# A change to a kernel

A Trainium2 kernel in raw Bass. Each change is traced through the code before it is run; then its result is given, and at the end why.

## The inputs

From the reference program:

~~~python
kernel_name = 'mk_adaln_d1_jaxref_r4_10b095'
~~~

The reference program's inputs, by name, type and shape:

~~~text
L0_attn_x: float32 [8, 1024, 512]
L0_attn_w_q: float32 [512, 512]
L0_attn_b_q: float32 [512]
L0_attn_w_k: float32 [512, 512]
L0_attn_b_k: float32 [512]
L0_attn_w_v: float32 [512, 512]
L0_attn_b_v: float32 [512]
L0_attn_w_o: float32 [512, 512]
L0_attn_b_o: float32 [512]
L0_ffn_gate_w: float32 [32, 512]
L0_ffn_bias_corr: float32 [32]
L0_ffn_up_w: float32 [32, 256, 512]
L0_ffn_down_w: float32 [32, 512, 256]
L0_ffn_shared_up_w: float32 [1024, 512]
L0_ffn_shared_down_w: float32 [512, 1024]
L0_c: float32 [8, 512]
L0_wmod: float32 [512, 3072]
~~~

## The kernel

This version passes the check below. Parts that the changes do not touch are left out, as marked.

~~~python
import numpy as np
import concourse.bass as bass
from concourse import mybir
from contextlib import ExitStack
FP32 = mybir.dt.float32
F32R = mybir.dt.float32r
BF16 = mybir.dt.bfloat16
I32 = mybir.dt.int32
U32 = mybir.dt.uint32
ALU = mybir.AluOpType
ACT = mybir.ActivationFunctionType
AX = mybir.AxisListType
P = 128
NB, S, D = 8, 1024, 512
T = NB * S
DK = D // P
# ... lines 17 to 19 left out
UNIT = 512
UT = UNIT // P
HALVES = S // UNIT
NE, NGR, EPG = 32, 8, 4
TOPG, TOPK = 4, 4
HID, HS, CAP = 256, 1024, 256
# ... lines 26 to 29 left out
SLOTS = NE * CAP
M_SA, M_CA, M_GA, M_SB, M_CB, M_GB = range(6)
def raw(ap):
    return ap.bitcast(FP32)
class Chain:
    def __init__(self, eng, sem, base):
        self.eng, self.sem, self.base, self.n = eng, sem, base, 0
# ... lines 37 to 39 left out
    def wait(self):
        self.sem.wait(self.eng, self.base + self.n)
class Sem:
    def __init__(self, sem, credit):
        self.sem, self.credit = sem, credit
    def wait(self, eng, value):
        low = value if isinstance(value, int) else value.min_val
        if isinstance(value, int) and value <= 0:
            return
        assert isinstance(value, int) or low + self.credit > 0, (self.sem, low)
        eng.wait_ge(self.sem, value + self.credit)
def hold(eng, sem, value, mark):
    sem.wait(eng, value)
    eng.sem_inc(mark.sem, 1)
class Scope:
    def __init__(self, nc, ctx, prefix, credit=16):
        self.nc, self.ctx, self.prefix, self.credit, self.all = nc, ctx, prefix, credit, []
    def sb(self, name, shape, dt):
        return self.ctx.enter_context(self.nc.sbuf_tensor(self.prefix + name, shape, dt))
    def ps(self, name, shape=(P, 512), dt=FP32):
        return self.ctx.enter_context(self.nc.psum_tensor(self.prefix + name, list(shape), dt))
    def sem(self, name, credit=None):
        sem = Sem(self.ctx.enter_context(self.nc.semaphore(self.prefix + name)),
                  self.credit if credit is None else credit)
        self.all.append(sem)
        return sem
    def sems(self, name, n, credit=None):
        return [self.sem(f"{name}{i}", credit) for i in range(n)]
    def give_credit(self, eng):
        for sem in self.all:
# ... lines 70 to 94 left out
def stage_modulation(nc, cT, wmod, mod_dram, h2_dram, info_dram, out):
    with ExitStack() as ctx:
# ... lines 97 to 104 left out
        ps = [s.ps(f"ps{j}", (NB, D)) for j in range(6)]
        SP_TILES = SLOTS // P
        zero = s.sb("zero", [P, D], FP32)
        pad_i = s.sb("pad_i", [P, SP_TILES], I32)
        info = s.sb("info", [P, SP_TILES, 2], FP32)
        pool_own, info_done = s.sem("pool_own"), s.sem("info")
# ... lines 111 to 178 left out
def stage_qkv(nc, x, wqkvT, bqk, bv, mod_dram, qk_dram, v_dram):
    with ExitStack() as ctx:
# ... lines 181 to 190 left out
        ident = s.sb("ident", [P, P], FP32)
# ... lines 192 to 200 left out
        ps_t = [s.ps(f"ps_t{n}") for n in range(2)]
        ps_m = [s.ps(f"ps_m{n}") for n in range(BANKS)]
        w_loaded, w_hi_done, w_lo_done = s.sem("w_loaded"), s.sem("w_hi_done"), s.sem("w_lo_done")
        consts, pool_own, dve_own = s.sem("consts"), s.sem("pool_own"), s.sem("dve_own")
        x_in, mod_in = s.sems("x_in", 2), s.sem("mod_in")
        var_done, std_done, norm_done, h_done = s.sem("var"), s.sem("std"), s.sem("norm"), s.sem("h")
        mul_done = s.sem("mul")
        tr_done, hi_done, lo_done = s.sem("tr"), s.sem("hi"), s.sem("lo")
# ... lines 209 to 214 left out
        def steps(eng, body):
            with eng.Fori(0, LAST) as b:
                for half in range(HALVES):
                    body(b, half, True)
            for half in range(HALVES):
                body(LAST, half, half + 1 < HALVES)
        @block.sync
        def _(sp):
# ... lines 223 to 238 left out
            def body(b, half, more):
                u = b * HALVES + half
                if more or half == 0:
                    if not isinstance(b, int) or b < LAST:
                        tr_done.wait(sp, DK * (u + 1))
                        load_x(b + 1, half)
                        if half == 0:
                            h_done.wait(sp, UT * (u + 2))
                            load_mod(b + 1)
                for n in range(NQK):
                    elo_done.wait(sp, NQK * u + n + 1)
                    which, g = (QHI, n) if n < NG else (KHI, n - NG)
                    for part, tile in ((0, out_hi), (1, out_lo)):
                        dst = qk_dram[which + part, bass.ds(b * NG + g, 1), :, half * UNIT:(half + 1) * UNIT]
                        sp.dma_start(dst.rearrange("o p t -> (o p) t"), raw(tile[n % RING][:, :])).then_inc(qk_out[n % RING].sem, 16)
                for t in range(UT):
                    ev_done.wait(sp, UT * u + t + 1)
                    tok = half * UNIT + t * P
                    dst = v_dram[bass.ds(b * NG, NG), tok:tok + P, :]
                    sp.dma_start(dst.rearrange("g t j -> t g j"),
                                 out_v[t][:, :].rearrange("p (g j) -> p g j", g=NG)).then_inc(v_out[t].sem, 16)
# ... lines 260 to 277 left out
            def body(b, half, more):
                if more:
                    u = b * HALVES + half
                    modulate(u + 1, 1 - half, b + half)
# ... lines 282 to 292 left out
            def body(b, half, more):
                u = b * HALVES + half
                mm_done.wait(act, NM * (u - 1))
                for k in range(DK):
                    tr_done.wait(act, DK * u + k + 1)
                    act.activation(hT_hi[half][:, k, :], ps_t[k % 2][:, :], ACT.Copy).then_inc(hi_done.sem, 1)
                if more:
                    root(u + 1)
                for n in range(NQK):
                    mm_done.wait(act, NM * u + n + 1)
                    use = (NQK // RING) * u + n // RING
                    qk_out[n % RING].wait(act, 32 * use)
                    act.activation(out_hi[n % RING][:, :], ps_m[n % BANKS][:, :], ACT.Identity,
                                   bias=bqk_sb[:, n:n + 1]).then_inc(ehi_done.sem, 1)
# ... lines 307 to 330 left out
            def body(b, half, more):
                u = b * HALVES + half
                for k in range(DK):
                    hi_done.wait(dve, DK * u + k + 1)
                    dve.tensor_tensor(hT_lo[half][:, k, :], ps_t[k % 2][:, :], raw(hT_hi[half][:, k, :]),
                                      ALU.subtract).then_inc(lo_done.sem, 1)
                if more:
                    layernorm(u + 1, 1 - half, b + half)
                for n in range(NQK):
                    ehi_done.wait(dve, NQK * u + n + 1)
                    dve.scalar_tensor_tensor(out_lo[n % RING][:, :], ps_m[n % BANKS][:, :], bqk_sb[:, n:n + 1],
                                             raw(out_hi[n % RING][:, :]), op0=ALU.add, op1=ALU.subtract).then_inc(elo_done.sem, 1)
                for t in range(UT):
                    mm_done.wait(dve, NM * u + NQK + t + 1)
                    v_out[t].wait(dve, 16 * u)
                    dve.tensor_tensor(out_v[t][:, :], ps_m[(NQK + t) % BANKS][:, :], bv_sb[:, :], ALU.add).then_inc(ev_done.sem, 1)
# ... lines 347 to 381 left out
def stage_attention(nc, qk_dram, v_dram, o_dram):
# ... lines 383 to 389 left out
    with ExitStack() as ctx:
# ... lines 391 to 404 left out
        ident = s.sb("ident", [P, P], FP32)
# ... lines 406 to 410 left out
        ps_o, ps_sum = s.ps("ps_o"), s.ps("ps_sum")
        q_in, v_in, m_in = s.sems("q_in", SLOT), s.sems("v_in", SLOT), s.sems("m_in", SLOT)
        pool_own, consts, ln_done, rec_done, mark = (s.sem(n) for n in ("pool_own", "consts", "ln", "rec", "mark"))
# ... lines 414 to 421 left out
        HT = UNIT // P
# ... lines 423 to 434 left out
        class Group:
            def __init__(self, g, slot, use):
                self.g, self.slot, self.use = g, slot, use
            def ahead(self, n):
                slot = self.slot + n
                return Group(self.g + n, slot % SLOT, self.use + slot // SLOT)
        def steps(step):
            LOOPS = (GROUPS - 3) // SLOT - 1
            def run(eng):
                first = Group(0, 0, 0)
                step(first, None)
                step(first.ahead(1), first)
                with eng.Fori(0, LOOPS) as i:
                    for j in range(SLOT):
                        prev = Group(i * SLOT, 0, i).ahead(j + 1)
                        step(prev.ahead(1), prev)
                for g in range(LOOPS * SLOT + 1, GROUPS):
                    prev = first.ahead(g)
                    step(prev.ahead(1) if g + 1 < GROUPS else None, prev)
            return run
# ... lines 455 to 459 left out
        def _(sp):
            s.give_credit(sp)
            def load(G):
                for tile, parts in ((qs, (QHI, QHI, QLO)), (ks, (KHI, KLO, KHI))):
                    for r, part in enumerate(parts):
                        src = qk_dram[part, bass.ds(G.g, 1), :, :].rearrange("o (h d) t -> d (o h) t", d=HD)
                        sp.dma_start(raw(tile[G.slot][r * HD:(r + 1) * HD, :, :]), src).then_inc(q_in[G.slot].sem, 16)
                src = v_dram[bass.ds(G.g, 1), :, :].rearrange("o (k p) j -> p (o k) j", p=P)
                sp.dma_start(vs[G.slot][:, :, :], src).then_inc(v_in[G.slot].sem, 16)
# ... lines 469 to 497 left out
        def _(pool):
# ... lines 499 to 504 left out
            pool.affine_select(out=mask_q[:, :], in_=mask_q[:, :], compare_op=ALU.is_ge, fill=MASKED, base=0,
                               pattern=[[-1, P]], channel_multiplier=1).then_inc(pool_own.sem, 1)
            pool.affine_select(out=mask_k[:, :], in_=mask_k[:, :], compare_op=ALU.is_ge, fill=MASKED, base=0,
                               pattern=[[1, P]], channel_multiplier=-1).then_inc(pool_own.sem, 1)
# ... lines 509 to 536 left out
        def _(act):
# ... lines 538 to 548 left out
            def step(cur, prev):
# ... lines 550 to 557 left out
                for c, (qh, kt) in enumerate(chunks):
                    col = max(kt * P - qh * UNIT, 0)
# ... lines 560 to 609 left out
        def _(pe):
            consts.wait(pe, 1)
            def step(cur, prev):
# ... lines 613 to 624 left out
                def accumulate(c, acc, lhs):
                    qh, kt = chunks[c]
                    col = max(kt * P - qh * UNIT, 0)
# ... lines 628 to 651 left out
                for c, (qh, kt) in enumerate(chunks):
                    col = max(kt * P - qh * UNIT, 0)
# ... lines 654 to 679 left out
def stage_project_route_shared(nc, x, o_dram, mod_dram, woT, bo, gateT, bias, upT, downT, h2_dram, info_dram, out):
    UP = HS // P
    RING = 4
    with ExitStack() as ctx:
        s = Scope(nc, ctx, "ffn_")
        wo_hi, wo_lo = s.sb("wo_hi", [P, DK, D], F32R), s.sb("wo_lo", [P, DK, D], F32R)
        up_hi, up_lo = s.sb("up_hi", [P, DK, HS], F32R), s.sb("up_lo", [P, DK, HS], F32R)
        dn_hi, dn_lo = s.sb("dn_hi", [P, UP, D], F32R), s.sb("dn_lo", [P, UP, D], F32R)
# ... lines 688 to 692 left out
        a_hi, a_lo = s.sb("a_hi", [P, UP, UNIT], F32R), s.sb("a_lo", [P, UP, UNIT], F32R)
        relu = [s.sb(f"relu{i}", [P, UNIT], FP32) for i in range(2)]
        att = s.sb("att", [P, D], FP32)
        mod = s.sb("mod", [P, 3, D], FP32)
        gb = s.sb("gb", [P, D], FP32)
        bo_sb = s.sb("bo", [P, D], FP32)
        bias_sb = s.sb("bias", [P, NE], FP32)
        ident = s.sb("ident", [P, P], FP32)
        before = s.sb("before", [P, P], BF16)
# ... lines 702 to 710 left out
        earlier_i, earlier = s.sb("earlier_i", [P, NGR, NGR], I32), s.sb("earlier", [P, NGR, NGR], FP32)
# ... lines 712 to 714 left out
        iota_i, iota = s.sb("iota_i", [P, NE], I32), s.sb("iota", [P, NE], FP32)
        onehot, picked = s.sb("onehot", [P, UT, TOPK, NE], FP32), s.sb("picked", [P, UT, TOPK, NE], FP32)
        weight, den = s.sb("weight", [P, UT, TOPK], FP32), s.sb("den", [P, UT], FP32)
# ... lines 718 to 720 left out
        tok_i, tok = s.sb("tok_i", [P, UT], I32), s.sb("tok", [P, UT], FP32)
        slot = [s.sb(f"slot{p}", [P, UT * TOPK], I32) for p in range(2)]
        info = [s.sb(f"info{p}", [P, UT * TOPK, 2], FP32) for p in range(2)]
        ps_t = [s.ps(f"ps_t{n}") for n in range(2)]
        ps_m = [s.ps(f"ps_m{n}") for n in range(RING)]
        ps_g, ps_pos = s.ps("ps_g"), s.ps("ps_pos")
        wraw = (h2, x_sb[1])
        w_in, w_hi_done, w_lo_done = s.sems("w_in", 2), s.sem("w_hi"), s.sem("w_lo")
        consts, pool_own, iotas, mark = s.sem("consts"), s.sem("pool_own"), s.sem("iotas"), s.sem("mark")
        o_in, x_in, mod_in, gb_in = s.sem("o_in"), s.sems("x_in", 2), s.sem("mod_in"), s.sem("gb_in")
        dve_own, var_done, std_done, norm_done = s.sem("dve_own"), s.sem("var"), s.sem("std"), s.sem("norm")
        mul_done, h_done = s.sem("mul"), s.sem("h")
        tr_done, hi_done, lo_done = s.sem("tr"), s.sem("hi"), s.sem("lo")
        gate_done, score_done, sel_done, pos_done = s.sem("gate"), s.sem("score"), s.sem("sel"), s.sem("pos")
        up_done, relu_done = s.sem("up"), s.sem("relu")
        sq_done, ahi_done, alo_done = s.sem("sq"), s.sem("ahi"), s.sem("alo")
        proj_done, att_done = s.sem("proj"), s.sem("att")
        down_done, fin_done, out_done = s.sem("down"), s.sem("fin"), s.sem("out")
        slot_done, slot_free = s.sem("slot"), s.sem("slot_free")
# ... lines 740 to 742 left out
        def steps(eng, body):
            with eng.Fori(0, LAST) as b:
                for half in range(HALVES):
                    body(b, half, True)
            for half in range(HALVES):
                body(LAST, half, half + 1 < HALVES)
# ... lines 749 to 821 left out
        def _(pool):
# ... lines 823 to 826 left out
            pool.affine_select(out=before[:, :], in_=before[:, :], compare_op=ALU.is_gt, fill=0.0, base=0,
                               pattern=[[1, P]], channel_multiplier=-1).then_inc(pool_own.sem, 1)
# ... lines 829 to 840 left out
            def body(b, half, more):
                u = b * HALVES + half
                if more:
                    modulate(*((b, 1) if half == 0 else (b + 1, 0)))
                hold(pool, slot_done, u + 1, mark)
                for j in range(UT * TOPK):
                    pool.indirect_dma_start(
                        info_dram[:, :], bass.IndirectOffsetOnAxis(slot[half][:, j:j + 1].bitcast(U32), 0),
                        info[half][:, j, :], None, bounds_check=SLOTS - 1, oob_is_err=False).then_inc(scattered[half].sem, 16)
            steps(pool, body)
        @block.scalar
        def _(act):
# ... lines 853 to 859 left out
            def body(b, half, more):
                u = b * HALVES + half
                up_done.wait(act, UP * u)
                for k in range(DK):
                    tr_done.wait(act, DK * u + k + 1)
                    act.activation(hT_hi[:, k, :], ps_t[k % 2][:, :], ACT.Copy).then_inc(hi_done.sem, 1)
                down_done.wait(act, UT * u)
                def high(n):
                    sq_done.wait(act, UP * u + n + 1)
                    act.activation(a_hi[:, n, :], relu[n % 2][:, :], ACT.Copy).then_inc(ahi_done.sem, 1)
                for n in range(UP):
                    up_done.wait(act, UP * u + n + 1)
                    alo_done.wait(act, UP * u + n - 1)
                    act.activation(relu[n % 2][:, :], ps_m[n % RING][:, :], ACT.Relu).then_inc(relu_done.sem, 1)
                    if n:
                        high(n - 1)
                high(UP - 1)
                if more:
                    root(u + 1)
                gate_done.wait(act, u + 1)
                act.activation(score[:, :, :].rearrange("p t e -> p (t e)"), ps_g[:, 0:UT * NE], ACT.Sigmoid).then_inc(score_done.sem, 1)
            steps(act, body)
        @block.vector
        def _(dve):
# ... lines 884 to 889 left out
            for n in range(NW):
                w_hi_done.wait(dve, n + 1)
                dve.tensor_tensor(pieces[n][2], raw_piece(n), raw(pieces[n][1]), ALU.subtract).then_inc(w_lo_done.sem, 1)
            consts.wait(dve, 32)
            LINKS = 2 * UT + 1 + STAT_LINKS + ROOT_LINKS
            def attend(b, half):
# ... lines 896 to 898 left out
                x_in[half].wait(dve, 16 * (b + 1))
                mod_in.wait(dve, 48 * (b + 1))
                for t in range(UT):
                    proj_done.wait(dve, UT * u + t + 1)
                    dve.tensor_tensor(att[:, :], ps_m[t % RING][:, :], bo_sb[:, :], ALU.add).then_inc(att_done.sem, 1)
# ... lines 904 to 916 left out
                tr_done.wait(dve, DK * u)
                h2_out.wait(dve, 16 * u)
                for t in range(UT):
                    dve.tensor_scalar(h2[:, t, :], xs[:, t, :], mv[:, t, 0:1], rstd[:, t:t + 1],
                                      ALU.subtract, ALU.mult).then_inc(norm_done.sem, 1)
            def groups(t):
                return t.rearrange("p (t g) -> p t g", t=UT)
            def choose(u):
                score_done.wait(dve, u + 1)
                dve.tensor_tensor(biased[:, :, :], score[:, :, :], bias_sb[:, :].unsqueeze(1).broadcast_to([P, UT, NE]), ALU.add)
                dve.drain()
# ... lines 928 to 930 left out
                dve.drain()
# ... lines 932 to 935 left out
                dve.drain()
                dve.tensor_tensor(second, second, third, ALU.max)
                dve.drain()
                dve.tensor_tensor(best, best, second, ALU.add)
                dve.drain()
# ... lines 941 to 945 left out
                dve.drain()
                dve.tensor_tensor(four(ties), four(ties), earlier[:, :, :].unsqueeze(1).broadcast_to([P, UT, NGR, NGR]), ALU.mult)
                dve.drain()
                dve.tensor_tensor(ahead[:, :, :], ahead[:, :, :], ties[:, :, :], ALU.add)
                dve.drain()
                dve.tensor_reduce(grp[:, 2, :], ahead[:, :, :], axis=AX.X, op=ALU.add)
                dve.memset(masked[:, :, :], 0.0)
                dve.drain()
                dve.tensor_single_scalar(chosen[:, :], grp[:, 2, :], float(TOPG), op=ALU.is_lt)
                dve.drain()
                dve.copy_predicated(masked[:, :, :].rearrange("p t (g r) -> p (t g) r", r=EPG),
                                    chosen[:, :].unsqueeze(2).broadcast_to([P, UG, EPG]), pairs)
                dve.drain()
                for t in range(UT):
                    dve.max(top[:, t, :], masked[:, t, :])
                dve.drain()
                for t in range(UT):
                    dve.max_index(top_idx[:, t, :], top[:, t, :], masked[:, t, :])
                dve.drain()
                dve.tensor_copy(expert[:, :, :], top_idx[:, :, 0:TOPK])
                dve.drain()
# ... lines 967 to 970 left out
                dve.drain()
                with nc.allow_low_precision("0 or 1"):
                    dve.tensor_reduce(sel[:, :, :], onehot[:, :, :, :].rearrange("p t k e -> p t e k"), axis=AX.X, op=ALU.add).then_inc(sel_done.sem, 1)
                dve.tensor_tensor(picked[:, :, :, :], onehot[:, :, :, :], score[:, :, :].unsqueeze(2).broadcast_to([P, UT, TOPK, NE]), ALU.mult)
                dve.drain()
                dve.tensor_reduce(weight[:, :, :], picked[:, :, :, :], axis=AX.X, op=ALU.add)
                dve.drain()
                dve.tensor_reduce(den[:, :], weight[:, :, :], axis=AX.X, op=ALU.add)
                dve.drain()
                dve.tensor_scalar_add(den[:, :], den[:, :], 1e-20)
                dve.drain()
                dve.reciprocal(den[:, :], den[:, :])
                dve.drain()
                dve.tensor_scalar_mul(den[:, :], den[:, :], ROUTE_SCALE)
            def give_slots(u, b, half):
# ... lines 986 to 992 left out
                dve.tensor_reduce(sel_sum[:, :], sel[:, :, :].rearrange("p t e -> p e t"), axis=AX.X, op=ALU.add)
                dve.drain()
                dve.tensor_tensor(sel_acc[:, :], sel_acc[:, :], sel_sum[:, :], ALU.add)
                dve.tensor_reduce(place[:, :, :], picked[:, :, :, :], axis=AX.X, op=ALU.add)
                dve.tensor_scalar_add(tok[:, :], tok[:, :], float(UNIT))
                dve.drain()
                dve.tensor_scalar(over[:, :, :], place[:, :, :], float(CAP), float(SLOTS), ALU.is_ge, ALU.mult)
                dve.scalar_tensor_tensor(place[:, :, :], expert[:, :, :], float(CAP), place[:, :, :], op0=ALU.mult, op1=ALU.add)
                dve.drain()
                dve.tensor_tensor(slot[half][:, :].rearrange("p (t k) -> p t k", t=UT), place[:, :, :], over[:, :, :], ALU.add).then_inc(slot_done.sem, 1)
            attend(0, 0)
            def body(b, half, more):
                u = b * HALVES + half
                for k in range(DK):
                    hi_done.wait(dve, DK * u + k + 1)
                    dve.tensor_tensor(hT_lo[:, k, :], ps_t[k % 2][:, :], raw(hT_hi[:, k, :]), ALU.subtract).then_inc(lo_done.sem, 1)
                def low(n):
                    ahi_done.wait(dve, UP * u + n + 1)
                    dve.tensor_tensor(a_lo[:, n, :], relu[n % 2][:, :], raw(a_hi[:, n, :]), ALU.subtract).then_inc(alo_done.sem, 1)
                for n in range(UP):
                    relu_done.wait(dve, UP * u + n + 1)
                    dve.tensor_tensor(relu[n % 2][:, :], relu[n % 2][:, :], relu[n % 2][:, :], ALU.mult).then_inc(sq_done.sem, 1)
# ... lines 1015 to 1017 left out
                if more:
# ... lines 1019 to 1021 left out
                for t in range(UT):
# ... lines 1023 to 1025 left out
                    dve.tensor_tensor(att[:, :], ps_m[t % RING][:, :], gb[:, :], ALU.mult).then_inc(fin_done.sem, 1)
                    fin_done.wait(dve, UT * u + t + 1)
                    dve.tensor_tensor(x_sb[half][:, t, :], x_sb[half][:, t, :], att[:, :], ALU.add).then_inc(out_done.sem, 1)
                give_slots(u, b, half)
            steps(dve, body)
        @block.tensor
        def _(pe):
            THREE = ((0, 0), (0, 1), (1, 0))
            def exact(bank, pairs):
                for i, (a, c) in enumerate(pairs):
                    for j, (m, n) in enumerate(THREE):
                        last = pe.matmul(bank, a[m], c[n], start=i + j == 0, stop=i + 1 == len(pairs) and j == 2)
                return last
            def project(b, half, free):
                u = b * HALVES + half
                o_in.wait(pe, 32 * (u + 1))
                for t in range(UT):
                    free(t)
                    cols = slice(t * P, (t + 1) * P)
                    exact(ps_m[t % RING][:, :], [((o_hi[:, g, cols], o_lo[:, g, cols]), (wo_hi[:, g, :], wo_lo[:, g, :]))
                                                 for g in range(NG)]).then_inc(proj_done.sem, 1)
            pool_own.wait(pe, 5)
# ... lines 1048 to 1050 left out
            def body(b, half, more):
                u = b * HALVES + half
                h_done.wait(pe, UT * (u + 1))
                for k in range(DK):
                    lo_done.wait(pe, DK * u + k - 1)
                    for t in range(UT):
                        last = pe.transpose(ps_t[k % 2][:, t * P:(t + 1) * P], h2[:, t, k * P:(k + 1) * P], ident[:, :])
                    last.then_inc(tr_done.sem, 1)
                lo_done.wait(pe, DK * (u + 1))
                score_done.wait(pe, u)
                for t in range(UT):
                    cols = slice(t * P, (t + 1) * P)
                    last = exact(ps_g[:, t * NE:(t + 1) * NE], [((hT_hi[:, k, cols], hT_lo[:, k, cols]), (gt_hi[:, k, :], gt_lo[:, k, :]))
                                                               for k in range(DK)])
                last.then_inc(gate_done.sem, 1)
                for n in range(UP):
                    if n < RING:
                        fin_done.wait(pe, UT * (u - 1) + n + 1)
                    else:
                        relu_done.wait(pe, UP * u + n - RING + 1)
                    cols = slice(n * P, (n + 1) * P)
                    exact(ps_m[n % RING][:, :], [((up_hi[:, k, cols], up_lo[:, k, cols]), (hT_hi[:, k, :], hT_lo[:, k, :]))
                                                 for k in range(DK)]).then_inc(up_done.sem, 1)
                if more:
                    project(*((b, 1) if half == 0 else (b + 1, 0)), lambda t: relu_done.wait(pe, UP * u + UP - RING + t + 1))
                alo_done.wait(pe, UP * (u + 1))
                for t in range(UT):
                    if more:
                        att_done.wait(pe, UT * (u + 1) + t + 1)
                    else:
                        relu_done.wait(pe, UP * (u + 1))
                    cols = slice(t * P, (t + 1) * P)
                    exact(ps_m[t % RING][:, :], [((a_hi[:, n, cols], a_lo[:, n, cols]), (dn_hi[:, n, :], dn_lo[:, n, :]))
                                                 for n in range(UP)]).then_inc(down_done.sem, 1)
                sel_done.wait(pe, u + 1)
                slot_done.wait(pe, u)
                for t in range(UT):
                    bank = ps_pos[:, t * NE:(t + 1) * NE]
                    pe.matmul(bank, before[:, :], sel[:, t, :], start=True, stop=False)
                    for t2 in range(t):
                        pe.matmul(bank, ones[:, :], sel[:, t2, :], start=False, stop=False)
                    last = pe.matmul(bank, ones[:, :], sel_acc[:, :], start=False, stop=True)
                last.then_inc(pos_done.sem, 1)
# ... lines 1094 to 1278 stand in the diff
    qk_dram = nc.dram_tensor("qk_parts", [4, NB * NG, P, S], FP32, kind="Internal").ap()
    v_dram = nc.dram_tensor("v_rows", [NB * NG, S, P], FP32, kind="Internal").ap()
    o_dram = nc.dram_tensor("o_parts", [2, NB * NG, P, S], FP32, kind="Internal").ap()
    h2_dram = nc.dram_tensor("h2_rows", [T + CAP, D], FP32, kind="Internal").ap()
    info_dram = nc.dram_tensor("slot_info", [SLOTS, 2], FP32, kind="Internal").ap()
    stage_modulation(nc, cT, wmod, mod_dram, h2_dram, info_dram, out)
    stage_qkv(nc, x, wqkvT, bqk, bv, mod_dram, qk_dram, v_dram)
    stage_attention(nc, qk_dram, v_dram, o_dram)
    stage_project_route_shared(nc, x, o_dram, mod_dram, woT, bo, gateT, bias, sh_upT, sh_downT, h2_dram, info_dram, out)
    stage_experts(nc, e_upT, e_downT, h2_dram, mod_dram, info_dram, out)
def kernel(L0_attn_x, L0_attn_w_q, L0_attn_b_q, L0_attn_w_k, L0_attn_b_k, L0_attn_w_v, L0_attn_b_v, L0_attn_w_o,
           L0_attn_b_o, L0_ffn_gate_w, L0_ffn_bias_corr, L0_ffn_up_w, L0_ffn_down_w, L0_ffn_shared_up_w,
           L0_ffn_shared_down_w, L0_c, L0_wmod):
    import concourse.bacc as bacc
    from concourse.bass_utils import run_bass_kernel_spmd
    a = np.asarray
    arrays = {
        "x": a(L0_attn_x),
        "cT": a(L0_c).T,
        "wmod": a(L0_wmod),
        "wqkvT": np.stack([a(w).T for w in (L0_attn_w_q, L0_attn_w_k, L0_attn_w_v)]),
        "bqk": np.concatenate([a(b).reshape(NG, P).T for b in (L0_attn_b_q, L0_attn_b_k)], axis=1),
        "bv": a(L0_attn_b_v).reshape(1, D),
        "woT": a(L0_attn_w_o).T,
        "bo": a(L0_attn_b_o).reshape(1, D),
        "gateT": a(L0_ffn_gate_w).T,
        "bias": a(L0_ffn_bias_corr).reshape(1, NE),
        "sh_upT": a(L0_ffn_shared_up_w).T,
# ... lines 1307 to 1313 left out
    out = nc.dram_tensor("out", (T + CAP, D), FP32, kind="ExternalOutput").ap()
    build(nc, *args, out)
    r = run_bass_kernel_spmd(nc, [arrays], core_ids=[0])
    return r.results[0]["out"][:T].reshape(NB, S, D)
~~~

## The check

Each version is built for the chip and then run in the instruction-level simulator with its race detector on. The run must end, and the outputs must be finite and agree with the reference within bounds. A version can fail by a data race, a semaphore race, a deadlock, NaN or inf, wrong values, a read of memory that it has not written, or a refusal by the build. The simulator fills memory that was never written with NaN and refuses most reads of bytes that still belong to an earlier tile.

## Change 1, to the kernel above

~~~diff
--- before.py
+++ after.py
@@ -1094,185 +1094,234 @@
             steps(pe, body)
 def stage_experts(nc, e_upT, e_downT, h2_dram, mod_dram, info_dram, out):
     J, HT = CAP // P, HID // P
+    AHEAD, R = 2, 4
+    NK = NB + 1
     with ExitStack() as ctx:
         s = Scope(nc, ctx, "exp_")
-        two = range(2)
+        two, ring = range(2), range(R)
         upr, dnr = ([s.sb(f"{n}{p}", sh, FP32) for p in two] for n, sh in (("upr", [P, DK, HID]), ("dnr", [P, HT, D])))
         up_hi, up_lo = ([s.sb(f"{n}{p}", [P, DK, HID], F32R) for p in two] for n in ("up_hi", "up_lo"))
         dn_hi, dn_lo = ([s.sb(f"{n}{p}", [P, HT, D], F32R) for p in two] for n in ("dn_hi", "dn_lo"))
-        info = [s.sb(f"info{p}", [P, J, 2], FP32) for p in two]
-        tok = [s.sb(f"tok{p}", [P, J], I32) for p in two]
-        row = [s.sb(f"row{p}", [P, J], I32) for p in two]
-        xg = [s.sb(f"xg{p}", [P, J, D], FP32) for p in two]
-        gbg = [s.sb(f"gbg{p}", [P, J, D], FP32) for p in two]
+        info = s.sb("info", [P, NE * J, 2], FP32)
+        tok_all = s.sb("tok_all", [P, NE * J], I32)
+        batch_i = s.sb("batch_i", [P, NE * J], I32)
+        batch = s.sb("batch", [P, NE * J], FP32)
+        iota_i, iota = s.sb("iota_i", [P, NK], I32), s.sb("iota", [P, NK], FP32)
+        tok_get = [s.sb(f"tok_get{r}", [P, J], I32) for r in ring]
+        tok_add = [s.sb(f"tok_add{r}", [P, J], I32) for r in ring]
+        weight = [s.sb(f"weight{r}", [P, J], FP32) for r in ring]
+        onehot = s.sb("onehot", [P, J, NK], FP32)
+        onehotT = [s.sb(f"onehotT{p}", [NK, CAP], F32R) for p in two]
+        gb = s.sb("gb", [NK, D], FP32)
+        gb_hi, gb_lo = s.sb("gb_hi", [NK, D], F32R), s.sb("gb_lo", [NK, D], F32R)
+        gate = s.sb("gate", [P, J, D], FP32)
+        xg = [s.sb(f"xg{r}", [P, J, D], FP32) for r in ring]
         xT_hi, xT_lo = ([s.sb(f"{n}{p}", [P, DK, CAP], F32R) for p in two] for n in ("xT_hi", "xT_lo"))
         relu = s.sb("relu", [P, HT, CAP], FP32)
-        a_hi, a_lo = s.sb("a_hi", [P, HT, CAP], F32R), s.sb("a_lo", [P, HT, CAP], F32R)
+        a_hi, a_lo = ([s.sb(f"{n}{p}", [P, HT, CAP], F32R) for p in two] for n in ("a_hi", "a_lo"))
         y = [s.sb(f"y{p}", [P, J, D], FP32) for p in two]
         ident = s.sb("ident", [P, P], FP32)
         ps_t = [s.ps(f"ps_t{n}") for n in range(2)]
-        ps_u = [s.ps(f"ps_u{n}") for n in range(HT)]
-        ps_y = [s.ps(f"ps_y{n}") for n in range(2 * J)]
-        w_in, info_in = s.sems("w_in", 2), s.sems("info_in", 2)
-        pool_own, mark = s.sem("pool_own"), s.sem("mark")
-        tok_done, row_done = s.sem("tok"), s.sem("row")
-        x_in, added = s.sems("x_in", 2, credit=0), s.sem("added", credit=0)
-        all_added = s.sem("all_added")
-        whi_done, wlo_done, dlo_done = s.sem("whi"), s.sem("wlo"), s.sem("dlo")
+        ps_u, ps_o = s.ps("ps_u"), s.ps("ps_o", (NK, CAP))
+        ps_y, ps_g = ([s.ps(f"{n}{j}") for j in range(J)] for n in ("ps_y", "ps_g"))
+        w_in = s.sems("w_in", 2)
+        consts, pool_own, iota_done = s.sem("consts"), s.sem("pool_own"), s.sem("iota")
+        x_in, added = s.sems("x_in", R, credit=0), s.sem("added", credit=0)
+        mark, added_seen = s.sem("mark"), s.sem("added_seen")
+        slots_done, gb_hi_done, gb_done = s.sem("slots"), s.sem("gb_hi"), s.sem("gb")
+        get_done, aux_done = s.sem("get"), s.sem("aux")
+        uphi_done, dnhi_done, uplo_done, dnlo_done = s.sem("uphi"), s.sem("dnhi"), s.sem("uplo"), s.sem("dnlo")
         tr_done, xhi_done, xlo_done = s.sem("tr"), s.sem("xhi"), s.sem("xlo")
         up_done, relu_done, sq_done = s.sem("up"), s.sem("relu"), s.sem("sq")
         ahi_done, alo_done = s.sem("ahi"), s.sem("alo")
-        dn_done, y_done = s.sem("dn"), s.sem("y")
+        ot_done, oht_done, gate_done = s.sem("ot"), s.sem("oht"), s.sem("gate")
+        y_mm, g_mm, y_done = s.sem("y_mm"), s.sem("g_mm"), s.sem("y")
         block = ctx.enter_context(nc.Block())
+        def live(e):
+            return not isinstance(e, int) or 0 <= e < NE
         def steps(eng, body):
-            with eng.Fori(0, NE // 2) as i:
-                for p in two:
-                    body(i * 2 + p, p, i)
+            for e in range(-AHEAD, 0):
+                body(e, R + e, -1)
+            with eng.Fori(0, NE // R - 1) as i:
+                for r in ring:
+                    body(i * R + r, r, i)
+            for r in ring:
+                body(NE - R + r, r, NE // R - 1)
         @block.sync
         def _(sp):
             s.give_credit(sp)
-            def body(e, p, i):
-                wlo_done.wait(sp, e - 1)
-                dlo_done.wait(sp, e - 1)
+            sp.dma_start(info[:, :, :], info_dram.rearrange("(n p) c -> p n c", p=P)).then_inc(consts.sem, 16)
+            sp.dma_start(gb[:, :], mod_dram[:, M_GB, :]).then_inc(consts.sem, 16)
+            def load(e, p):
+                uplo_done.wait(sp, e - 1)
+                dnlo_done.wait(sp, e - 1)
                 sp.dma_start(upr[p][:, :, :], e_upT[bass.ds(e, 1), :, :].rearrange("o (k p) n -> p (o k) n", p=P)).then_inc(w_in[p].sem, 16)
                 sp.dma_start(dnr[p][:, :, :], e_downT[bass.ds(e, 1), :, :].rearrange("o (k p) n -> p (o k) n", p=P)).then_inc(w_in[p].sem, 16)
-                y_done.wait(sp, J * (e - 1))
-                sp.dma_start(info[p][:, :, :], info_dram[bass.ds(e * CAP, CAP), :].rearrange("(j p) c -> p j c", p=P)).then_inc(info_in[p].sem, 16)
-            def relay(e):
-                hold(sp, added, 16 * J * (e + 1), all_added)
             for e in two:
-                body(e, e, 0)
+                load(e, e)
             with sp.Fori(1, NE // 2) as i:
                 for p in two:
-                    body(i * 2 + p, p, i)
-                    relay(i * 2 + p - 2)
-            for e in (NE - 2, NE - 1):
-                relay(e)
+                    load(i * 2 + p, p)
         @block.gpsimd
         def _(pool):
             make_identity(pool, ident, pool_own, 0)
-            def body(e, p, i):
-                hold(pool, row_done, e + 1, mark)
-                xlo_done.wait(pool, 2 * (e - 1))
-                pool.sem_inc(mark.sem, 1)
-                y_done.wait(pool, J * (e - 1))
-                pool.sem_inc(mark.sem, 1)
+            pool.iota(iota_i[:, :], pattern=[[1, NK]], base=0, channel_multiplier=0).then_inc(iota_done.sem, 1)
+            def gather(e, slot):
+                hold(pool, get_done, e + 1, mark)
                 for j in range(J):
-                    pool.indirect_dma_start(xg[p][:, j, :], None, h2_dram[:, :],
-                                            bass.IndirectOffsetOnAxis(tok[p][:, j:j + 1].bitcast(U32), 0)).then_inc(x_in[p].sem, 16)
-                    pool.indirect_dma_start(gbg[p][:, j, :], None, mod_dram.rearrange("b m d -> (b m) d"),
-                                            bass.IndirectOffsetOnAxis(row[p][:, j:j + 1].bitcast(U32), 0)).then_inc(x_in[p].sem, 16)
-                dn_done.wait(pool, J * (e - 1))
-                pool.sem_inc(mark.sem, 1)
-                whi_done.wait(pool, 2 * (e + 1))
-                pool.tensor_tensor(dn_lo[p][:, :, :], dnr[p][:, :, :], raw(dn_hi[p][:, :, :]), ALU.subtract).then_inc(dlo_done.sem, 1)
-            def add(e, p):
-                y_done.wait(pool, J * (e + 1))
-                pool.sem_inc(mark.sem, 1)
+                    pool.indirect_dma_start(xg[slot][:, j, :], None, h2_dram[:, :],
+                                            bass.IndirectOffsetOnAxis(tok_get[slot][:, j:j + 1].bitcast(U32), 0)).then_inc(x_in[slot].sem, 16)
+            def add(e, r):
                 if not isinstance(e, int) or e:
-                    hold(pool, added, 16 * J * e, mark)
+                    hold(pool, added, 16 * J * e, added_seen)
+                hold(pool, y_done, J * (e + 1), mark)
                 for j in range(J):
-                    pool.indirect_dma_start(out[:, :], bass.IndirectOffsetOnAxis(tok[p][:, j:j + 1].bitcast(U32), 0),
-                                            y[p][:, j, :], None, compute_op=ALU.add).then_inc(added.sem, 16)
-            body(0, 0, 0)
-            body(1, 1, 0)
-            add(0, 0)
-            with pool.Fori(1, NE // 2) as i:
-                for p in two:
-                    body(i * 2 + p, p, i)
-                    add(i * 2 + p - 1, 1 - p)
-            add(NE - 1, 1)
+                    pool.indirect_dma_start(out[:, :], bass.IndirectOffsetOnAxis(tok_add[r][:, j:j + 1].bitcast(U32), 0),
+                                            y[r % 2][:, j, :], None, compute_op=ALU.add).then_inc(added.sem, 16)
+            def body(e, r):
+                if not isinstance(e, int) or e + R < NE:
+                    gather(e + R, r)
+                add(e, r)
+            for n in ring:
+                gather(n, n)
+            body(0, 0)
+            with pool.Fori(0, NE // R - 2) as i:
+                for r in ring:
+                    body(i * R + r + 1, (r + 1) % R)
+            for e in range(NE - 2 * R + 1, NE):
+                body(e, e % R)
+            added.wait(pool, 16 * J * NE)
         @block.scalar
         def _(act):
-            def weights(e, p, i):
-                w_in[p].wait(act, 32 * (i + 1))
-                dn_done.wait(act, J * (e - 1))
-                act.activation(up_hi[p][:, :, :], upr[p][:, :, :], ACT.Copy).then_inc(whi_done.sem, 1)
-                act.activation(dn_hi[p][:, :, :], dnr[p][:, :, :], ACT.Copy).then_inc(whi_done.sem, 1)
-            def body(e, p, i, more=True):
-                if more:
-                    weights(e + 1, 1 - p, i + p)
-                for n in range(2):
-                    tr_done.wait(act, 2 * e + n + 1)
-                    act.activation(xT_hi[p][:, 2 * n:2 * n + 2, :].rearrange("p k c -> p (k c)"), ps_t[n][:, :], ACT.Copy).then_inc(xhi_done.sem, 1)
-                for n in range(HT):
-                    up_done.wait(act, HT * e + n + 1)
-                    if n == 0:
-                        alo_done.wait(act, e)
-                    act.activation(relu[:, n, :], ps_u[n][:, 0:CAP], ACT.Relu).then_inc(relu_done.sem, 1)
-                sq_done.wait(act, e + 1)
-                act.activation(a_hi[:, :, :], relu[:, :, :], ACT.Copy).then_inc(ahi_done.sem, 1)
-            weights(0, 0, 0)
-            with act.Fori(0, NE // 2 - 1) as i:
-                for p in two:
-                    body(i * 2 + p, p, i)
-            body(NE - 2, 0, NE // 2 - 1)
-            body(NE - 1, 1, NE // 2 - 1, more=False)
+            consts.wait(act, 32)
+            act.activation(gb_hi[:, :], gb[:, :], ACT.Copy).then_inc(gb_hi_done.sem, 1)
+            def body(e, r, i):
+                half = i * (R // 2)
+                if live(e + 2):
+                    w_in[r % 2].wait(act, 32 * (half + (r + 2) // 2 + 1))
+                    up_done.wait(act, e + 1)
+                    act.activation(up_hi[r % 2][:, :, :], upr[r % 2][:, :, :], ACT.Copy).then_inc(uphi_done.sem, 1)
+                if live(e + 1):
+                    q = (r + 1) % 2
+                    y_mm.wait(act, J * e)
+                    act.activation(dn_hi[q][:, :, :], dnr[q][:, :, :], ACT.Copy).then_inc(dnhi_done.sem, 1)
+                if live(e + 2):
+                    for n in range(2):
+                        tr_done.wait(act, 2 * (e + 2) + n + 1)
+                        act.activation(xT_hi[r % 2][:, 2 * n:2 * n + 2, :].rearrange("p k c -> p (k c)"), ps_t[n][:, :], ACT.Copy).then_inc(xhi_done.sem, 1)
+                if live(e + 1):
+                    up_done.wait(act, e + 2)
+                    alo_done.wait(act, e + 1)
+                    act.activation(relu[:, :, :].rearrange("p n c -> p (n c)"), ps_u[:, :], ACT.Relu).then_inc(relu_done.sem, 1)
+                    ot_done.wait(act, e + 2)
+                    act.activation(onehotT[q][:, :], ps_o[:, :], ACT.Copy).then_inc(oht_done.sem, 1)
+                    sq_done.wait(act, e + 2)
+                    act.activation(a_hi[q][:, :, :], relu[:, :, :], ACT.Copy).then_inc(ahi_done.sem, 1)
+                if live(e):
+                    y_done.wait(act, J * e)
+                    for j in range(J):
+                        g_mm.wait(act, J * e + j + 1)
+                        act.activation(gate[:, j, :], ps_g[j][:, :], ACT.Copy).then_inc(gate_done.sem, 1)
+            steps(act, body)
         @block.vector
         def _(dve):
-            def tokens(e, p, i):
-                info_in[p].wait(dve, 16 * (i + 1))
-                all_added.wait(dve, e - 1)
-                dve.tensor_copy(tok[p][:, :], info[p][:, :, 0]).then_inc(tok_done.sem, 1)
-                tok_done.wait(dve, e + 1)
-                dve.tensor_single_scalar(row[p][:, :], tok[p][:, :], S.bit_length() - 1, op=ALU.logical_shift_right)
-                dve.drain()
-                dve.tensor_scalar(row[p][:, :], row[p][:, :], 6.0, float(M_GB), ALU.mult, ALU.add).then_inc(row_done.sem, 1)
-                whi_done.wait(dve, 2 * e + 1)
-                dve.tensor_tensor(up_lo[p][:, :, :], upr[p][:, :, :], raw(up_hi[p][:, :, :]), ALU.subtract).then_inc(wlo_done.sem, 1)
-            def body(e, p, i, more=True):
-                if more:
-                    tokens(e + 1, 1 - p, i + p)
-                for n in range(2):
-                    xhi_done.wait(dve, 2 * e + n + 1)
-                    dve.tensor_tensor(xT_lo[p][:, 2 * n:2 * n + 2, :].rearrange("p k c -> p (k c)"), ps_t[n][:, :],
-                                      raw(xT_hi[p][:, 2 * n:2 * n + 2, :]).rearrange("p k c -> p (k c)"), ALU.subtract).then_inc(xlo_done.sem, 1)
-                relu_done.wait(dve, HT * (e + 1))
-                dve.tensor_tensor(relu[:, :, :], relu[:, :, :], relu[:, :, :], ALU.mult).then_inc(sq_done.sem, 1)
-                ahi_done.wait(dve, e + 1)
-                dve.tensor_tensor(a_lo[:, :, :], relu[:, :, :], raw(a_hi[:, :, :]), ALU.subtract).then_inc(alo_done.sem, 1)
-                x_in[p].wait(dve, 64 * (i + 1))
-                for j in range(J):
-                    dn_done.wait(dve, J * e + j + 1)
-                    dve.scalar_tensor_tensor(y[p][:, j, :], ps_y[p * J + j][:, :], info[p][:, j, 1:2], gbg[p][:, j, :],
-                                             op0=ALU.mult, op1=ALU.mult).then_inc(y_done.sem, 1)
-            tokens(0, 0, 0)
-            with dve.Fori(0, NE // 2 - 1) as i:
-                for p in two:
-                    body(i * 2 + p, p, i)
-            body(NE - 2, 0, NE // 2 - 1)
-            body(NE - 1, 1, NE // 2 - 1, more=False)
+            consts.wait(dve, 32)
+            dve.tensor_copy(tok_all[:, :], info[:, :, 0])
+            iota_done.wait(dve, 1)
+            dve.tensor_copy(iota[:, :], iota_i[:, :])
+            dve.drain()
+            dve.tensor_single_scalar(batch_i[:, :], tok_all[:, :], S.bit_length() - 1, op=ALU.logical_shift_right)
+            for r in ring:
+                dve.tensor_copy(tok_get[r][:, :], tok_all[:, r * J:(r + 1) * J]).then_inc(get_done.sem, 1)
+            dve.drain()
+            dve.tensor_copy(batch[:, :], batch_i[:, :]).then_inc(slots_done.sem, 1)
+            gb_hi_done.wait(dve, 1)
+            dve.tensor_tensor(gb_lo[:, :], gb[:, :], raw(gb_hi[:, :]), ALU.subtract).then_inc(gb_done.sem, 1)
+            slots_done.wait(dve, 1)
+            def body(e, r, i):
+                if live(e + 1):
+                    n, q = (r + 1) % R, (r + 1) % 2
+                    cols = bass.ds((e + 1) * J, J)
+                    added_seen.wait(dve, e - 3)
+                    dve.tensor_copy(tok_add[n][:, :], tok_all[:, cols])
+                    dve.tensor_copy(weight[n][:, :], info[:, cols, 1])
+                    ot_done.wait(dve, e + 1)
+                    dve.tensor_tensor(onehot[:, :, :], batch[:, cols].unsqueeze(2).broadcast_to([P, J, NK]),
+                                      iota[:, :].unsqueeze(1).broadcast_to([P, J, NK]), ALU.is_equal).then_inc(aux_done.sem, 1)
+                if live(e) and live(e + R):
+                    tr_done.wait(dve, 2 * (e + 1))
+                    dve.tensor_copy(tok_get[r][:, :], tok_all[:, bass.ds((e + R) * J, J)]).then_inc(get_done.sem, 1)
+                if live(e + 2):
+                    uphi_done.wait(dve, e + 3)
+                    dve.tensor_tensor(up_lo[r % 2][:, :, :], upr[r % 2][:, :, :], raw(up_hi[r % 2][:, :, :]), ALU.subtract).then_inc(uplo_done.sem, 1)
+                if live(e + 1):
+                    dnhi_done.wait(dve, e + 2)
+                    dve.tensor_tensor(dn_lo[q][:, :, :], dnr[q][:, :, :], raw(dn_hi[q][:, :, :]), ALU.subtract).then_inc(dnlo_done.sem, 1)
+                if live(e + 2):
+                    for n in range(2):
+                        xhi_done.wait(dve, 2 * (e + 2) + n + 1)
+                        dve.tensor_tensor(xT_lo[r % 2][:, 2 * n:2 * n + 2, :].rearrange("p k c -> p (k c)"), ps_t[n][:, :],
+                                          raw(xT_hi[r % 2][:, 2 * n:2 * n + 2, :]).rearrange("p k c -> p (k c)"), ALU.subtract).then_inc(xlo_done.sem, 1)
+                if live(e + 1):
+                    relu_done.wait(dve, e + 2)
+                    dve.tensor_tensor(relu[:, :, :], relu[:, :, :], relu[:, :, :], ALU.mult).then_inc(sq_done.sem, 1)
+                    ahi_done.wait(dve, e + 2)
+                    dve.tensor_tensor(a_lo[q][:, :, :], relu[:, :, :], raw(a_hi[q][:, :, :]), ALU.subtract).then_inc(alo_done.sem, 1)
+                if live(e):
+                    added_seen.wait(dve, e - 1)
+                    for j in range(J):
+                        gate_done.wait(dve, J * e + j + 1)
+                        dve.scalar_tensor_tensor(y[r % 2][:, j, :], ps_y[j][:, :], weight[r][:, j:j + 1], gate[:, j, :],
+                                                 op0=ALU.mult, op1=ALU.mult).then_inc(y_done.sem, 1)
+            steps(dve, body)
         @block.tensor
         def _(pe):
             THREE = ((0, 0), (0, 1), (1, 0))
             pool_own.wait(pe, 2)
-            def body(e, p, i):
-                x_in[p].wait(pe, 64 * (i + 1))
-                for n in range(2):
-                    xlo_done.wait(pe, 2 * (e - 1) + n + 1)
-                    for k in (2 * n, 2 * n + 1):
-                        for j in range(J):
-                            col = (k % 2) * CAP + j * P
-                            last = pe.transpose(ps_t[n][:, col:col + P], xg[p][:, j, k * P:(k + 1) * P], ident[:, :])
-                    last.then_inc(tr_done.sem, 1)
-                xlo_done.wait(pe, 2 * (e + 1))
-                wlo_done.wait(pe, e + 1)
-                relu_done.wait(pe, HT * e)
-                for n in range(HT):
-                    for k in range(DK):
-                        for a, c in THREE:
-                            last = pe.matmul(ps_u[n][:, 0:CAP], (up_hi, up_lo)[a][p][:, k, n * P:(n + 1) * P],
-                                             (xT_hi, xT_lo)[c][p][:, k, :], start=k + a + c == 0, stop=k == DK - 1 and a == 1)
+            gb_done.wait(pe, 1)
+            def body(e, r, i):
+                p, q = r % 2, (r + 1) % 2
+                if live(e + 2):
+                    slot = (r + 2) % R
+                    x_in[slot].wait(pe, 16 * J * (i + (r + 2) // R + 1))
+                    for n in range(2):
+                        xlo_done.wait(pe, 2 * (e + 1) + n + 1)
+                        for k in (2 * n, 2 * n + 1):
+                            for j in range(J):
+                                col = (k % 2) * CAP + j * P
+                                last = pe.transpose(ps_t[n][:, col:col + P], xg[slot][:, j, k * P:(k + 1) * P], ident[:, :])
+                        last.then_inc(tr_done.sem, 1)
+                if live(e + 1):
+                    xlo_done.wait(pe, 2 * (e + 2))
+                    uplo_done.wait(pe, e + 2)
+                    relu_done.wait(pe, e + 1)
+                    for n in range(HT):
+                        for k in range(DK):
+                            for a, c in THREE:
+                                last = pe.matmul(ps_u[:, n * CAP:(n + 1) * CAP], (up_hi, up_lo)[a][q][:, k, n * P:(n + 1) * P],
+                                                 (xT_hi, xT_lo)[c][q][:, k, :], start=k + a + c == 0, stop=k == DK - 1 and a == 1)
                     last.then_inc(up_done.sem, 1)
-                alo_done.wait(pe, e + 1)
-                dlo_done.wait(pe, e + 1)
-                y_done.wait(pe, J * (e - 1))
-                for j in range(J):
-                    for n in range(HT):
-                        for a, c in THREE:
-                            last = pe.matmul(ps_y[p * J + j][:, :], (a_hi, a_lo)[a][:, n, j * P:(j + 1) * P],
-                                             (dn_hi, dn_lo)[c][p][:, n, :], start=n + a + c == 0, stop=n == HT - 1 and a == 1)
-                    last.then_inc(dn_done.sem, 1)
+                    aux_done.wait(pe, e + 2)
+                    oht_done.wait(pe, e + 1)
+                    for j in range(J):
+                        last = pe.transpose(ps_o[:, j * P:(j + 1) * P], onehot[:, j, :], ident[:, :])
+                    last.then_inc(ot_done.sem, 1)
+                if live(e):
+                    oht_done.wait(pe, e + 1)
+                    gate_done.wait(pe, J * e)
+                    for j in range(J):
+                        for half in (gb_hi, gb_lo):
+                            last = pe.matmul(ps_g[j][:, :], onehotT[p][:, j * P:(j + 1) * P], half[:, :], start=half is gb_hi, stop=half is gb_lo)
+                        last.then_inc(g_mm.sem, 1)
+                    alo_done.wait(pe, e + 1)
+                    dnlo_done.wait(pe, e + 1)
+                    y_done.wait(pe, J * e)
+                    for j in range(J):
+                        for n in range(HT):
+                            for a, c in THREE:
+                                last = pe.matmul(ps_y[j][:, :], (a_hi, a_lo)[a][p][:, n, j * P:(j + 1) * P],
+                                                 (dn_hi, dn_lo)[c][p][:, n, :], start=n + a + c == 0, stop=n == HT - 1 and a == 1)
+                        last.then_inc(y_mm.sem, 1)
             steps(pe, body)
 def build(nc, x, cT, wmod, wqkvT, bqk, bv, woT, bo, gateT, bias, sh_upT, sh_downT, e_upT, e_downT, out):
     mod_dram = nc.dram_tensor("mod_rows", [NB + 1, 6, D], FP32, kind="Internal").ap()
~~~

### Trace

1. The hunks in order, all in `stage_experts`.
 - Constants: `AHEAD, R = 2, 4`, `NK = 9`.
 - SBUF: whole-table `info`, `tok_all`, `batch`; rings `tok_get`, `tok_add`, `weight`, `xg` of 4; `onehot`, `onehotT`, `gb`, `gb_hi`, `gb_lo`, one `gate`; `a_hi`/`a_lo` doubled.
 - PSUM: `ps_t` x2, one `ps_u`, `ps_o`, `ps_y` x2, `ps_g` x2.
 - Semaphores: `dn_done` goes; `y_mm`, `g_mm`, `gate_done`, `ot_done`, `oht_done`, `aux_done`, `get_done`, `added_seen` come.
 - `steps`: e = -2, -1, then 0..27 in a loop, then 28..31.
 - SP: two constant loads and a weight ring.
 - Pool: four early gathers, then `body(e)` = gather e+4, add e.
 - ACT, DVE and PE: bodies skewed over experts e+2, e+1 and e.

2. Space and shapes. PSUM counts 2+1+1+2+2 = 8 banks, exactly the 8 that exist. `ps_u` holds 2x256 fp32 = 512 columns, one bank. Its two groups run one after the other, so the second `start` clears bits only after the first group is finished. `ps_o` is 9 x 256 fp32, within a bank. The large SBUF buffers add up to roughly 110 KiB per partition, far below the limit. A padding token of T = 8192 or more, below 8448, shifts right by 10 to 8, inside the 9 one-hot columns and inside `mod_dram`'s NB + 1 rows. Closed.

3. Are the weight waits correct? At e=-2, r=2, i=-1: half=-2 and 32*(-2+2+1) = 32. At e=0: 32*(0+1+1) = 64, expert 2 in parity 0. At e=28, i=7: half=14, giving 32*16 = 512, expert 30's sixteenth load of parity 0. `load(e)` waits `uplo_done` and `dnlo_done` at e-1, so expert e-2's raw weights have been read by DVE, and by ACT before that. `up_hi` waits `up_done` e+1, releasing expert e; `dn_hi` waits `y_mm` J*e, releasing e-1. Closed.

4. Gather ring. At e=-2, slot 0, PE waits 32*(-1+1+1) = 32 on `x_in[0]`. At e=2, slot 0, i=0, it waits 64, for expert 4. `tok_get[r]` is rewritten for e+4 only after `tr_done.wait(dve, 2 * (e + 1))`. Those transposes followed the full `x_in` wait, so both the old gather's index read and the read of `xg` are over. Pool covers e=0, then 1..24, then 25..31, and gathers stop at expert 31. `get_done` reaches 4 in the prologue and e+5 in body e, matching `hold(pool, get_done, e + 1, mark)` for each gathered expert. Closed.

5. Scatter ring. `added_seen` = v means experts below v have been added. Writing `y[r % 2]` for e needs expert e-2 added, thus v >= e-1, which is the wait. Does `added_seen.wait(dve, e - 3)` suffice for `tok_add` of expert e+1, whose previous user e-3 needs v >= e-2? Taken alone it does not. However, DVE's preceding body already waited for (e-1)-1 = e-2 before its `y` writes, so the slot is free. In the first bodies the slot has no previous user. Closed by that earlier wait.

6. One-hot path. DVE writes `onehot` for e+1 after `ot_done` e+1, so the transpose of e is finished. PE waits `aux_done` e+2 and then transposes into `ps_o`, after `oht_done` e+1 freed it. ACT writes `onehotT[q]`; the earlier reader of that parity, expert e-1, finished under the `g_mm` wait in ACT's preceding body. `batch`, `iota` and `tok_all` are written before a `drain` or before `slots_done.wait(dve, 1)`. `weight` is copied before `onehot`, whose increment leads through PE and ACT back to DVE before it is used. Closed.

7. Cycle check at middle body e=5. PE needs `uplo_done` 7 and `xlo_done` 14 from DVE body 4, then `aux_done` 7 from the start of DVE body 5. DVE's start needs `ot_done` 6 from PE body 4. ACT needs `up_done` 7 and `ot_done` 7 from PE body 5, both before PE's gate section. PE's output section needs `alo_done` 6 and `y_done` 10, from DVE body 4. Pool's expert-4 add posts the `added_seen` 4 that DVE's `y` step needs. No cycle appears.

8. Output banks. The removed DVE code waited `dn_done.wait(dve, J * e + j + 1)` before reading `ps_y`. The new code is `gate_done.wait(dve, J * e + j + 1)` and then `dve.scalar_tensor_tensor(y[r % 2][:, j, :], ps_y[j][:, :], ...)`. Does `gate_done` imply that expert e's down matmul is complete? ACT increments it after `g_mm.wait(act, J * e + j + 1)` and the copy out of `ps_g[j]`. PE increments `g_mm` in the gate matmul loop, which stands before `alo_done.wait(pe, e + 1)` and before every matmul into `ps_y`. The chain therefore ends ahead of the down projection.

9. Is there another path? The only wait on `y_mm` is ACT's `y_mm.wait(act, J * e)`, which covers experts through e-1. For e=0 it is the integer 0 and `Sem.wait` returns at once. For e=5 it asks for 10, while expert 5's two increments bring 11 and 12. DVE's other waits in body e are `ot_done` e+1, `tr_done` 2(e+1), `uphi_done`, `dnhi_done`, `xhi_done`, `relu_done` e+2 and `ahi_done` e+2. They reach at most PE's transpose and up sections of body e, and those also precede the `ps_y` matmuls. `added_seen` concerns older experts. Nothing orders `y_mm` of expert e before DVE's read.

10. First trip, e=0. PE finishes `g_mm` 1 and 2 and starts six matmuls into `ps_y[0]`, then six into `ps_y[1]`. Meanwhile ACT copies `ps_g[0]`, raises `gate_done` to 1, and DVE may read `ps_y[0]`. The Trainium skill's PSUM page says two engines on one bank and quadrant at once raise `PSUM_COLLISION`, and its rule is to guard by bank. PE's in-order matmuls do not help, since the awaited matmul is the earlier one. The reverse direction is sound: `y_done.wait(pe, J * e)` keeps PE off the bank until expert e-1 was read. The last trip, e=31, has the same gap: `gate_done` 64 follows `g_mm` 64, with no wait on `y_mm` 64.

11. Weighing. Slots, counts, banks and loop ends close. The missing order between the matmul writes of `ps_y[j]` and DVE's read holds for every expert. Stale or wrong values may follow on some schedules, but the unordered pair exists on all of them and is first met at expert 0. The race detector should report the PE write of `ps_y` against the DVE read.

Verdict before the run: it fails with a data race (chance of passing: 4 in 100).

### Result

The version failed with a data race.

~~~text
PsumBankConflict: PSUM bank conflict (core 0): DVE READ(exp_ps_y0) and the earlier PE WRITE(exp_ps_y0) both use PSUM bank 4, partitions 0-31, and nothing orders them: the earlier instruction is PE instruction #15982 and engine DVE is only synchronized with PE instructions through #15974.
Prior Instruction I-14881 :  PE Matmult out=[dt.float32@exp_ps_y0_set:[[512, 128], [1, 512]]] in=[dt.float32r@exp_dn_hi0_set+512:[[1024, 128], [1, 512]], dt.float32r@exp_a_lo0_set+256:[[512, 128], [1, 128]]] start_tensor_calc=False stop_tensor_calc=True tile_size=(128, 128) tile_position=(0, 0)  update:S[exp_y_mm]++1
Current Instruction I-14497 : DVE TensorScalarPtr wait:S[exp_gate]>=R[DVE_tmp_14494] out=[dt.float32@exp_y0_set:[[1024, 128], [1, 512]]] in=[dt.float32@exp_ps_y0_set:[[512, 128], [1, 512]], dt.float32@exp_weight0_set:[[2, 128], [1, 1]], dt.float32@exp_gate_set:[[1024, 128], [1, 512]]] op0=AluOpType.mult reverse0=False op1=AluOpType.mult reverse1=False apply_transpose=False is_tensor_scalar_addr=False is_scalar_tensor_tensor=True is_tensor_tensor_scan=False negate_second_output=False  update:S[exp_y]++1
~~~

## Trying a fix

Steps 8 to 10 found this fault. DVE's `exp_gate` wait on `exp_ps_y0` reaches PE #15974, the `g_mm` matmul for j=0. Two gate and six down matmuls later comes #15982, the writer that raises `exp_y_mm`. DVE must wait on that count for every j.

~~~diff
--- before.py
+++ after.py
@@ -1272,4 +1272,5 @@
                     for j in range(J):
                         gate_done.wait(dve, J * e + j + 1)
+                        y_mm.wait(dve, J * e + j + 1)
                         dve.scalar_tensor_tensor(y[r % 2][:, j, :], ps_y[j][:, :], weight[r][:, j:j + 1], gate[:, j, :],
                                                  op0=ALU.mult, op1=ALU.mult).then_inc(y_done.sem, 1)
~~~

`y_mm` rises on the last matmul into `ps_y[j]`, so the count J*e+j+1 orders that bank's writes before DVE's read at every expert. PE's output section for e needs only `alo_done` and `dnlo_done` e+1, `y_done` J*e and the earlier `aux_done` e+2, all raised before this wait, so no cycle forms. Space is unchanged. A second fault in the reworked rings that the early stop hid is the remaining risk. Chance of passing: 87 in 100.

The patched version passed the check.

The run confirms that the one added wait removes the reported conflict and that nothing further shows in the simulator; the patched version was not run on a chip. The patch cures the fault and keeps the overlap of DVE's read of `ps_y[0]` with the matmuls into `ps_y[1]`. The forecast's "needs only" is false: PE body e also waits, among others, for `oht_done` e+1 and `gate_done` J*e, which close no cycle either.

## Why change 1 failed

The rule comes from the code and the message: a PSUM read must be ordered after the last matmul whose result it takes, through a wait that reaches that matmul's completion. In the version before the change, `dn_done.wait(dve, J * e + j + 1)` stood there.

A chip could be harmed as well (not run): a DVE read that overlaps the matmuls can return wrong data, and one that comes early takes an old or partial sum.

The trace in hindsight. The forecast before the run was right. Step 8 decided it, by following `gate_done` back to `g_mm`, and step 9 showed that no other wait reaches the down matmuls.

One detail of step 9 is false: for ACT's `y_mm` wait at e=0, "it is the integer 0 and `Sem.wait` returns at once". In `steps`, e=0 is a trip of the `Fori` loop, so the value is an expression; `wait_ge` is issued with target 0 + 16, the credit. It still says nothing about expert 0's matmuls, so the finding stands.

The patched version keeps the rings, weight waits and skew, so under the simulator the findings of steps 3 to 7 hold.

To carry over. When a restructured pipeline replaces the semaphore in front of a PSUM read, trace the new semaphore back to the instruction that raises it and check that it is, or completes only after, the last matmul whose result the read takes, and not only an earlier matmul group on the same engine.
